# Two attention stages with layer norms and an expert mixture

A Trainium2 kernel in raw Bass, and a series of changes to it. Each change is traced through the code, then its result is given.

DVE normalises x in four units, PE transposes and projects it, ACT evacuates the queries and their first bf16 part, DVE splits off the other two parts, and SP stores the three to DRAM and reloads them as stacked rows. The first attention then runs over NQ = 32 blocks kappa. PE scores rows into ring banks 0 to 3, DVE reduces them to maxima, and the maxima are split, turned by PE and loaded by SP into `q_stack` as shift rows. PE then scores columns into banks 4 to 6, ACT takes the Exp into `probs`, PE multiplies by the values into bank 7 and ACT evacuates the result. Each engine runs its own program in order, and explicit counting semaphores order the engines and the DMAs against each other.

## The inputs

The reference program's inputs, by name, type and shape:

~~~text
L0_attn_queries: float32 [8, 512, 128]
L0_attn_keys: float32 [1, 512, 128]
L0_attn_values: float32 [1, 512, 128]
L0_attn_Wq_w: float32 [128, 128]
L0_attn_Wq_b: float32 [128]
L0_attn_Wk_w: float32 [128, 128]
L0_attn_Wk_b: float32 [128]
L0_attn_Wv_w: float32 [128, 128]
L0_attn_Wv_b: float32 [128]
L0_ffn_in_proj_w: float32 [384, 128]
L0_ffn_in_proj_b: float32 [384]
L0_ffn_out_proj_w: float32 [128, 128]
L0_ffn_out_proj_b: float32 [128]
L0_ffn_ln1_g: float32 [128]
L0_ffn_ln1_b: float32 [128]
L0_ffn_ln2_g: float32 [128]
L0_ffn_ln2_b: float32 [128]
L0_ffn_wg: float32 [128, 8]
L0_ffn_w1: float32 [8, 128, 512]
L0_ffn_b1: float32 [8, 512]
L0_ffn_w2: float32 [8, 512, 128]
L0_ffn_b2: float32 [8, 128]
~~~

## The kernel

This version passes the check below. Parts that the changes do not touch are left out, as marked.

~~~python
import math
import numpy as np
P = 128
D = 128
B = 8
S = 512
G = S // P
NH, DH = 16, 8
NH2, HD2 = 4, 32
E, FF = 8, 512
E2 = E // 2
FC = FF // P
CAP = B * S // E
T = G * B
QB = 4
NQ = NH * B // QB
TC = S // P
PAIR = 2
BL = QB // PAIR
HALF = P // 2
PARTS = 3
PRODUCTS = [(0, 0), (1, 0), (2, 0), (0, 1), (1, 1), (0, 2)]
KROWS = DH * len(PRODUCTS)
SHIFT_ROW = KROWS
KALL = KROWS + PARTS
KPAD = 96
EPS = 1e-5
IT = NH // PAIR
NT = P // 16
QPG = 2
ACT_WEIGHS, POOL_SUMS = [0, 2, 4, 6], [0, 3, 5, 6]
DVE_WEIGHS = [b for b in range(B) if b not in ACT_WEIGHS]
DVE_SUMS = [b for b in range(B) if b not in POOL_SUMS]
def count(of, g, b):
    return len(of) * g + of.index(b) + 1
def four_back(g, b):
    return (g, b - 4) if b >= 4 else (g - 1, b + 4)
class Chain:
    def __init__(self, engine, sem):
        self.engine, self.sem, self.n = engine, sem, 0
    def done(self, ins):
        ins.then_inc(self.sem, 1)
        self.n += 1
        return ins
    def wait(self):
        self.engine.wait_ge(self.sem, self.n)
def build(nc, x, keys, values, wq, bq, wk, bk, wv, bv, win, bin_, wout, bout,
# ... lines 48 to 51 left out
    ALU, ACT, AX = mybir.AluOpType, mybir.ActivationFunctionType, mybir.AxisListType
    ADD, SUB, MUL, MAX = ALU.add, ALU.subtract, ALU.mult, ALU.max
    with ExitStack() as ctx:
        def sb(name, shape, dt=F32):
            return ctx.enter_context(nc.sbuf_tensor(name, shape, dt))
        def sem(name):
            return ctx.enter_context(nc.semaphore(name))
        q_dram = nc.dram_tensor("q_parts_dram", (PARTS, P, B * S), BF16, kind="Internal").ap()
        k_dram = nc.dram_tensor("k_rows_dram", (NH, KROWS, S), BF16, kind="Internal").ap()
        a_dram = nc.dram_tensor("attended_dram", (B, NH, DH + 1, S), F32, kind="Internal").ap()
        inv_dram = nc.dram_tensor("inverses_dram", (NH // G, S // D, B, D), F32, kind="Internal").ap()
        ps = ctx.enter_context(nc.psum_tensor("ps", [P, 8, 512], F32))
        X = sb("X", [P, G, B, D])
        XN = sb("XN", [P, G, B, D])
# ... lines 66 to 74 left out
        W = sb("W", [P, E, D])
# ... lines 76 to 102 left out
        INV = view(space1, 3072, [B, D])
        YT = view(space1, 0, [G, B, P])
        YT_tiles = view(space1, 0, [G, NT, B, 16])
        q_parts = view(space2, 0, [PARTS, B * S], BF16)
        QF, KF, VT = (view(space2, k * 2 * B * P, [2, NT, P]) for k in range(3))
        SE = view(space2, 0, [4, E, D])
        e_sum = view(space2, 4 * E * D, [len(DVE_SUMS), D])
        q_stack = view(space3, 0, [4, BL * S], BF16)
        EX = view(space3, 0, [QPG, 16, P])
# ... lines 112 to 115 left out
        ET = view(space4, 0, [QPG, 16, P])
        qf = [view(space5, 0, [S]), view(space5, S, [S]), view(space6, 0, [S]), view(space6, S, [S])]
        rest = view(space5, 1024, [2, S])
        v_heads = view(space5, 2048, [TC, NH, 32])
        OT = view(space5, 0, [G, B, P])
        kv_in = view(space6, 0, [2, TC, D])
        kvT = view(space6, 1024, [2, S])
        k_rest = view(space6, 2048, [2, S])
        k_parts = view(space6, 3072, [PARTS, S], BF16)
        A = view(space6, 0, [G, B, D])
        k_rows = view(space7, 0, [2, S], BF16)
        SM = view(space8, 0, [16, P])
# ... lines 128 to 132 left out
        neg_half = sb("neg_half", [P, B])
        v_tmp = sb("v_tmp", [P, TC, D])
        row_max = sb("row_max", [P, 2, QB * TC])
        max_rest = sb("max_rest", [P, 2, QB * TC])
        max_parts = sb("max_parts", [P, 2, PAIR, PARTS, BL * TC], BF16)
        max_turned = sb("max_turned", [PARTS * QB * TC, 2, P], BF16)
        attended = sb("attended", [P, 2, S])
        st6 = sb("st6", [P, B, 6])
        small = sb("small", [P, 5, B])
        SC = sb("SC", [P, 2 * G, 16, B])
        PC = sb("PC", [P, 2 * G, 16, B])
# ... lines 144 to 163 left out
        s_vset = sem("v_heads_set")
        s_ql = [sem(f"stack_loaded{j}") for j in range(4)]
        s_kl = [sem(f"k_rows_loaded{j}") for j in range(2)]
        s_full, s_free = sem("rows_scored"), sem("rows_reduced")
        s_split, s_shift = sem("max_split"), sem("shift_loaded")
        s_sc, s_pr = sem("columns_scored"), sem("probs_ready")
        s_pv, s_pve = sem("pv_ready"), sem("pv_evacuated")
        s_ast = [sem("attended_stored0"), sem("attended_stored1")]
        (s_al, s_dl, s_rc, s_rs, s_rb, s_r1, s_st, s_r2, s_n2, s_n2l, s_r3) = (sem(n) for n in
# ... lines 173 to 190 left out
        UNITS = [[(g, b) for g in gs for b in bs] for bs in (range(0, QB), range(QB, B)) for gs in (range(0, 2), range(2, 4))]
        x_tok = x.rearrange("b (g p) f -> g p b f", p=P)
        out_tok = out.rearrange("b (g p) f -> g p b f", p=P)
        def norm_variance(dve, ch, src, st6, small):
# ... lines 195 to 204 left out
            ch.done(dve.scalar_tensor_tensor(small[:, 4, :], diff, D / 4.0, diff, MUL, MUL))
            ch.done(dve.tensor_scalar(mean, mean, 0.5, None, MUL))
            ch.wait()
            ch.done(dve.tensor_tensor(var, var, small[:, 4, :], ADD))
            ch.wait()
            dve.tensor_scalar(var, var, 1.0 / D, EPS, MUL, ADD).then_inc(s_var, 1)
        def norm_invert(dve, ch, k, small):
            dve.wait_ge(s_sd, k + 1)
            ch.done(dve.reciprocal(small[:, 3, :], small[:, 2, :]))
            ch.wait()
        def norm_apply(dve, src, dst, small, which=range(B)):
            for b in which:
                ins = dve.tensor_scalar(dst(b), src(b), small[:, 0, b:b + 1], small[:, 3, b:b + 1], SUB, MUL)
            return ins
        def norm(dve, ch, k, src, dst):
            norm_variance(dve, ch, src, st6, small)
            norm_invert(dve, ch, k, small)
            return norm_apply(dve, src, dst, small)
        def tiles(t, g):
            return lambda b: t[:, g, b, :]
        LAST1, LAST2, NORM4 = G + 1, G + 2, 2 * G + 2
        LN1 = [G] + [G + 2 + g for g in range(1, G)]
        NORM = 8
        def root(act, k, small=small):
            act.wait_ge(s_var, k + 1)
            act.activation(small[:, 2, :], small[:, 2, :], ACT.Sqrt).then_inc(s_sd, 1)
        q_bank = lambda b: b if b < QB else 6 + b % 2
        def project_q(act, b):
            act.wait_ge(s_qp, b + 1)
            if b >= QB:
                act.wait_ge(s_qs, b - QB + 1)
            act.activation(qf[b % QB], ps[:, q_bank(b), :], ACT.Relu, bias=bias_col[:, 0:1])
            act.activation(q_parts[:, 0, b * S:(b + 1) * S], ps[:, q_bank(b), :], ACT.Relu,
                           bias=bias_col[:, 0:1]).then_inc(s_qe, 1)
        W1T_BANK, W_BANK, C_BANK = 6, 5, 4
        def turn_b1(pe):
            for c in range(FC):
                mm = pe.transpose(ps[:, C_BANK, c * E:(c + 1) * E], b1_sb[:, c * P:(c + 1) * P], ident[0:E, 0:E])
            mm.then_inc(s_b1t, 1)
        def fold_weights(pe, r):
            pe.wait_ge(s_w12[r], 32)
            def turn_w1(e):
                if e >= 2:
                    pe.wait_ge(s_w1c, e - 1)
                for c in range(FC):
                    mm = pe.transpose(ps[:, W1T_BANK + e % 2, c * P:(c + 1) * P],
                                      w1_sb[r][:, e % E2, c * P:(c + 1) * P], ident[:])
                mm.then_inc(s_w1t, 1)
            turn_w1(E2 * r)
            pe.wait_ge(s_b1c, 1)
            for j in range(E2):
# ... lines 256 to 258 left out
                pe.wait_ge(s_w1c, e + 1)
                if j == 0 and r:
                    pe.wait_ge(s_Wc, r)
                for c in range(FC):
# ... lines 263 to 266 left out
                for j in range(E2):
                    mm = pe.matmul(ps[32 * j:32 * j + 32, C_BANK, P * (1 + r):P * (2 + r)], b1T[:, c, E2 * r + j, :],
                                   w2_sb[r][j][:, c, :], start=(c == 0), stop=(c == FC - 1))
            mm.then_inc(s_bw, 1)
        def copy_weights(act, r):
            if r == 0:
                act.wait_ge(s_b1t, 1)
                act.wait_ge(s_const, 5)
                act.copy(b1T[:].rearrange("p c e z -> p (c e) z")[:, :, 0:1],
                         ps[:, C_BANK, 0:FC * E].rearrange("p (k o) -> p k o", o=1)).then_inc(s_b1c, 1)
            for e in range(E2 * r, E2 * r + E2):
                act.wait_ge(s_w1t, e + 1)
                if e >= 2:
                    act.wait_ge(s_wu, e - 1)
                act.copy(w1T[:, e % 2], ps[:, W1T_BANK + e % 2, :]).then_inc(s_w1c, 1)
                if e == 2:
                    root(act, 3)
        def copy_folded(act, r):
            act.wait_ge(s_wu, E2 * (r + 1))
            act.copy(W[:, E2 * r:E2 * r + E2].rearrange("p e d -> p (e d)"), ps[:, W_BANK, :]).then_inc(s_Wc, 1)
        def bcast(row, k):
            return row.rearrange("p (o f) -> p o f", o=1).broadcast_to([P, k, D])
        def back_end_sp(sp):
            for g in range(G):
                if g < G - 1:
                    sp.wait_ge(s_y2, g + 1)
                else:
                    sp.wait_ge(s_y2l, 1)
                sp.dma_start(out_tok[g], A[:, g]).then_inc(s_out, 16)
            sp.wait_ge(s_out, 16 * G)
        def pool_norm(pool, ch, src, dst):
# ... lines 298 to 303 left out
            ch.done(pool.tensor_tensor(square, diff, diff, MUL))
            ch.done(pool.tensor_scalar(mean, mean, 0.5, None, MUL))
            ch.wait()
            ch.done(pool.tensor_scalar(square, square, D / 4.0, None, MUL))
            ch.wait()
            ch.done(pool.tensor_tensor(var, var, square, ADD))
# ... lines 310 to 318 left out
        def pool_divide(pool, ch, g):
            pool.wait_ge(s_al, 64 * (g + 1))
            pool.wait_ge(s_rb, 64 * (g + 1))
            ch.done(pool.tensor_tensor(A[:, g], A[:, g], INV, MUL))
            ch.wait()
            pool.tensor_tensor(A[:, g], A[:, g], XN[:, g], ADD).then_inc(s_r1, 1)
        def pool_residual(pool, ch, g):
            pool.wait_ge(s_st, 2 * g + 1)
            ch.done(pool_norm(pool, ch, A[:, g], A[:, g]))
            ch.wait()
            pool.tensor_tensor(X[:, g], X[:, g], A[:, g], ADD).then_inc(s_r2, 1)
        def pool_input(pool, ch, g):
            pool.wait_ge(s_st, 2 * g + 2)
            pool_norm(pool, ch, X[:, g], A[:, g]).then_inc(s_n2, 1)
            pool.wait_ge(s_n2, g + 1)
            pool.tensor_tensor(XN[:, g], A[:, g], bcast(rows[:, 4, :], B), ADD).then_inc(s_r3, 1)
        def dve_invert(dve, g):
            dve.wait_ge(s_dl, 64 * (g + 1))
            dve.reciprocal(den_sb[:], den_sb[:]).then_inc(s_rc, 1)
        def dve_statistics(dve, ready, g, src, tc):
            if tc == 0:
                dve.wait_ge(ready, g + 1)
            for b in (2 * tc, 2 * tc + 1):
                ins = dve.bn_stats(st6p[:, b, :], src[:, g, b, :])
            if tc == TC - 1:
                ins.then_inc(s_st, 1)
        def back_end_pool(pool, ch):
# ... lines 346 to 368 left out
            def add_up(g, b):
                if b in DVE_WEIGHS:
                    pool.wait_ge(s_wd, count(DVE_WEIGHS, g, b))
                else:
                    pool.wait_ge(s_wa, count(ACT_WEIGHS, g, b))
                e = SE[:, b % 4]
# ... lines 375 to 381 left out
            def affine(g):
                pool.wait_ge(s_n4, g + 1)
                ch.done(pool.tensor_tensor(A[:, g], A[:, g], bcast(rows[:, 2, :], B), MUL))
                ch.wait()
                pool.tensor_tensor(A[:, g], A[:, g], bcast(rows[:, 3, :], B), ADD).then_inc(s_aff, 1)
            def last_residual(g):
                pool.wait_ge(s_n5, g + 1)
                pool.tensor_tensor(same(A[:, g]), same(A[:, g]), same(X[:, g]), ADD).then_inc(s_y2, 1)
            def group(g, norm4, norm5):
                for b in POOL_SUMS:
                    add_up(g, b)
                    if b == 5 and norm4 and g < G - 1:
                        affine(g - 1)
                if norm5:
                    last_residual(g - 2)
# ... lines 397 to 401 left out
        EXPERT_BANKS = [4, 6, 2, 0]
        def back_end_pe(pe):
            def turn(src, banks, done):
                for b in range(B):
                    mm = pe.transpose(ps[:, banks + b // 4, (b % 4) * P:(b % 4 + 1) * P], src[:, b, :], ident[:])
                mm.then_inc(done, 1)
            def turn_tokens(g, bank=4):
                if g < G - 1:
                    pe.wait_ge(s_n2, g + 1)
                else:
                    pe.wait_ge(s_n2l, 1)
                turn(A[:, g], bank, s_t)
# ... lines 414 to 437 left out
            def route(g, bank):
                pe.wait_ge(s_y1c, 2 * g + 2)
                for b in range(B):
                    mm = pe.matmul(ps[:, bank, b * E:(b + 1) * E], YT[:, g, b, :], wg_sb[:], start=True, stop=True)
                mm.then_inc(s_lg, 1)
            pe.wait_ge(s_rows, 16 * 6)
            pe.wait_ge(s_pve, NQ)
            pe.wait_ge(s_pr, NQ * 16)
            turn_tokens(0)
            turn_tokens(1, 0)
# ... lines 448 to 452 left out
            for q in range(2 * G):
                g, half = q // QPG, q % QPG
                for pair in range(2):
                    pe.wait_ge(s_ex, NH2 * q + 2 * (pair + 1))
                    if pair == 0 and q >= 1:
                        pe.wait_ge(s_ot, q)
# ... lines 459 to 492 left out
            def experts(t):
                bank = EXPERT_BANKS[t % 4]
                for half in range(2):
                    pe.matmul(ps[:, bank + half, :], ones_stack[:], c_stack[:, half * 512:half * 512 + 512],
                              start=True, stop=False)
                    mm = pe.matmul(ps[:, bank + half, :], YT[:, t // B, t % B, :],
                                   W[:].rearrange("p e d -> p (e d)")[:, half * 512:half * 512 + 512],
                                   start=False, stop=True)
                mm.then_inc(s_xp, 1)
# ... lines 502 to 527 left out
        def back_end_act(act):
            def copy_tokens(g, bank=4):
                act.wait_ge(s_t, g + 1)
                for half in range(2):
                    act.copy(YT_tiles[:, g, :, 4 * half:4 * half + 4, :].rearrange("p t b n -> p b t n"),
                             ps[:, bank + half, :].rearrange("p (b t n) -> p b t n", b=4, n=16)).then_inc(s_yt, 1)
            def project(g, between=None, bank=4):
                for j, dst, first in ((0, QF, bank + 2), (1, KF, bank)):
                    act.wait_ge(s_pj, 3 * g + j + 1)
                    act.activation(same(dst[:, g % 2]), ps[:, first:first + 2, :].rearrange("p a b -> p (a b)"),
                                   ACT.Identity, bias=bias_col[:, 3 + j:4 + j]).then_inc(s_qkv, 1)
                    if j == 0 and between:
                        between()
                act.wait_ge(s_pj, 3 * g + 3)
                act.copy(same(VT[:, g % 2]), ps[:, bank + 2:bank + 4, :].rearrange("p a b -> p (a b)")).then_inc(s_qkv, 1)
# ... lines 543 to 546 left out
            def copy_y1(g, bank):
                act.wait_ge(s_y1t, g + 1)
                for half in range(2):
                    act.copy(same(YT[:, g, 4 * half:4 * half + 4]), ps[:, bank + half, :]).then_inc(s_y1c, 1)
            def copy_logits(g, bank):
                act.wait_ge(s_lg, g + 1)
                act.copy(logits[:, g * B * E:(g + 1) * B * E], ps[:, bank, 0:B * E]).then_inc(s_lgc, 1)
            def softmax_exp(q):
                act.wait_ge(s_sub, q + 1)
                act.activation(PC[:, q].rearrange("p a b -> p (a b)"), SC[:, q].rearrange("p a b -> p (a b)"),
                               ACT.Exp, scale=1.0 / math.sqrt(HD2)).then_inc(s_e2, 1)
            softmax_exp(0)
            softmax_exp(1)
            for q in range(2 * G):
                g, half = q // QPG, q % QPG
                for pair in range(2):
                    act.wait_ge(s_ext, 2 * q + pair + 1)
                    act.copy(ET[:, half, 8 * pair:8 * pair + 8, :].rearrange("p a b -> p (a b)"),
                             ps[:, 4 + 2 * pair:6 + 2 * pair, :].rearrange("p a b -> p (a b)")).then_inc(s_et, 1)
                act.wait_ge(s_av, q + 1)
                for t in range(4):
# ... lines 568 to 607 left out
            def apply(g, ready, scale, done, which=range(B)):
                act.wait_ge(ready, g + 1)
                for b in which:
                    ins = act.activation(A[:, g, b, :], A[:, g, b, :], ACT.Identity, scale=scale[:, 3, b:b + 1],
                                         bias=scale[:, 4, b:b + 1])
                ins.then_inc(done, 1)
# ... lines 614 to 636 left out
        def back_end_dve(dve, ch):
# ... lines 638 to 648 left out
            def normalise(q):
                dve.wait_ge(s_e2, q + 1)
                ch.done(dve.tensor_reduce(sm2[:, q], PC[:, q], AX.X, ADD))
                ch.wait()
                ch.done(dve.reciprocal(sm2[:, q], sm2[:, q]))
                ch.wait()
                dve.tensor_tensor(PC[:, q], PC[:, q], sm2[:, q].rearrange("p (a o) -> p a o", o=1).broadcast_to([P, 16, B]),
                                  MUL).then_inc(s_soft, 1)
            def ln1(g, k):
                dve.wait_ge(s_op, g + 1)
                dve.tensor_tensor(same(A[:, g]), ps[:, 6:8, :].rearrange("p a b -> p (a b)"), same(XN[:, g]),
                                  ADD).then_inc(s_res, 1)
                dve.wait_ge(s_res, g + 1)
                return norm(dve, ch, k, tiles(A, g), tiles(A, g))
# ... lines 663 to 671 left out
            ch.wait()
            norm(dve, ch, LAST2, tiles(X, last), tiles(A, last)).then_inc(s_n2l, 1)
            for g in range(2, G):
                for half in range(QPG):
# ... lines 676 to 695 left out
            L = logits[:].rearrange("p (t e) -> p t e", e=E)
# ... lines 697 to 742 left out
            def sum_up(g, b):
                if b in DVE_WEIGHS:
                    dve.wait_ge(s_wd, count(DVE_WEIGHS, g, b))
                else:
                    dve.wait_ge(s_wa, count(ACT_WEIGHS, g, b))
                ch.done(dve.tensor_reduce(e_sum[:, DVE_SUMS.index(b)], SE[:, b % 4].rearrange("p e d -> p d e"), AX.X, ADD))
                ch.wait()
                dve.tensor_tensor(A[:, g, b, :], A[:, g, b, :], e_sum[:, DVE_SUMS.index(b)], ADD).then_inc(s_sv, 1)
            def shift(small):
                return dve.scalar_tensor_tensor(small[:, 4, :], small[:, 0, :], -1.0, small[:, 3, :], MUL, MUL)
            def variance4(g):
                dve.wait_ge(s_sp, len(POOL_SUMS) * (g + 1))
                dve.wait_ge(s_sv, len(DVE_SUMS) * (g + 1))
                if g >= 1:
                    dve.wait_ge(s_n4, g)
                norm_variance(dve, ch, tiles(A, g), st6, small)
            def scale4(g):
                norm_invert(dve, ch, NORM4 + 2 * g, small)
                shift(small).then_inc(s_i4, 1)
            def variance5(g, others_applied):
                dve.wait_ge(s_aff, g + 1)
                if others_applied:
                    dve.wait_ge(s_n5, g)
                norm_variance(dve, ch, tiles(A, g), st6p, smallp)
            def scale5(g):
                norm_invert(dve, ch, NORM4 + 2 * g + 1, smallp)
                shift(smallp).then_inc(s_i5, 1)
            def group(g, norm4, norm5, others_applied=False):
                for b in range(B):
                    tile(g, b)
                    if b - 1 in DVE_SUMS:
                        sum_up(g, b - 1)
                    if b == 1 and norm5:
                        variance5(g - 2, others_applied)
                    if b == 2 and norm4:
                        variance4(g - 1)
                    if b == 3 and norm5:
                        scale5(g - 2)
                    if b == 4 and norm4:
                        scale4(g - 1)
                if B - 1 in DVE_SUMS:
# ... lines 784 to 788 left out
            def affine(g):
                ch.done(dve.tensor_tensor(A[:, g], A[:, g], bcast(rows[:, 2, :], B), MUL))
                ch.wait()
                dve.tensor_tensor(A[:, g], A[:, g], bcast(rows[:, 3, :], B), ADD).then_inc(s_aff, 1)
# ... lines 793 to 811 left out
        def _(sp):
# ... lines 813 to 815 left out
            for j, row in enumerate((bq, bk, bv)):
                sp.dma_start(bias_col[:, j:j + 1], row.rearrange("(p o) -> p o", o=1)).then_inc(s_b, 16)
            sp.dma_start(bv_row[:], bv.rearrange("(o f) -> o f", o=1).broadcast_to([P, D])).then_inc(s_bc, 16)
            def load_weights(r):
                es = slice(E2 * r, E2 * r + E2)
                sp.dma_start(w1_sb[r], w1[es].rearrange("e p f -> p e f")).then_inc(s_w12[r], 16)
                if r == 0:
                    sp.dma_start(view(space4, E2 * FF, [E2, FC, D]),
                                 w2[es].rearrange("e (c p) d -> p e c d", p=P)).then_inc(s_w12[r], 16)
                else:
                    sp.dma_start(view(space3, 2048, [E2, FC, D]),
                                 w2[es].rearrange("e (c p) d -> p e c d", p=P)).then_inc(s_w12[r], 16)
            sp.dma_start(b1_sb[:], b1).then_inc(s_b1, 16)
            load_weights(0)
            for j in range(3):
                sp.dma_start(bias_col[:, 3 + j:4 + j], bin_[j * P:(j + 1) * P].rearrange("(p o) -> p o", o=1)).then_inc(s_bin, 16)
            load_weights(1)
            sp.wait_ge(s_ks, 1)
# ... lines 834 to 842 left out
            def store_q(half):
                sp.wait_ge(s_qs, QB * (half + 1))
                cols = slice(half * QB * S, (half + 1) * QB * S)
                sp.dma_start(q_dram[:, :, cols].rearrange("r p s -> p r s"), q_parts[:, :, cols]).then_inc(s_qst[half], 16)
            def load_stack(kappa):
                i, c = kappa // 4, kappa % 4
                buf = kappa % 4
                qs = slice(c * BL * S, (c + 1) * BL * S)
                for a in range(PAIR):
                    lo, r = (PAIR * i + a) * DH, HALF * a
                    for n in (3, 2, 1):
                        sp.dma_start(q_stack[r:r + n * DH, buf, :], q_dram[0:n, lo:lo + DH, qs]).then_inc(s_ql[buf], 16)
                        r += n * DH
            def load_keys(i):
                for a in range(PAIR):
                    sp.dma_start(k_rows[HALF * a:HALF * a + KROWS, i % 2, :], k_dram[PAIR * i + a]).then_inc(s_kl[i % 2], 16)
            def load_shift(kappa):
                for a in range(PAIR):
                    rows_a = slice(HALF * a + SHIFT_ROW, HALF * a + KALL)
                    turned = slice(PARTS * BL * TC * a, PARTS * BL * TC * (a + 1))
                    sp.dma_start(q_stack[rows_a, kappa % 4, :].rearrange("r (c s) -> r c s", s=P),
                                 max_turned[turned, kappa % 2, :]).then_inc(s_shift, 16)
            def store_attended(kappa):
                i, c = kappa // 4, kappa % 4
                for m in range(QB):
                    dst = a_dram[c * BL + m // PAIR, PAIR * i + m % PAIR]
                    sp.dma_start(dst, attended[32 * m:32 * m + DH + 1, kappa % 2, :]).then_inc(s_ast[kappa % 2], 16)
# ... lines 870 to 878 left out
            def store_inverses(g):
                sp.wait_ge(s_rc, g + 1)
                sp.dma_start(inv_dram.rearrange("h j b f -> (h j b) f"), den_sb[:]).then_inc(s_rs, 16)
            def load_inverses(g):
                sp.wait_ge(s_rs, 16 * (g + 1))
                for h in range(NH // G):
                    src = inv_dram[h:h + 1].rearrange("o j b f -> o j (b f)").broadcast_to([DH, S // D, B * D])
                    sp.dma_start(same(INV[32 * h:32 * h + 32]), src).then_inc(s_rb, 16)
            store_q(0)
            sp.wait_ge(s_kst, 16 * len(PRODUCTS))
            sp.wait_ge(s_const, 6)
            load_keys(0)
            sp.wait_ge(s_qst[0], 16)
            load_stack(0)
            load_stack(1)
            sp.wait_ge(s_free, 9)
            load_shift(0)
            store_q(1)
            sp.wait_ge(s_qst[1], 16)
            load_stack(2)
            sp.wait_ge(s_csplit, 1)
            c_rows = c_stack[0:PARTS, :].rearrange("q (r j d) -> q r j d", r=2, d=D)
            for j in range(E2):
                sp.dma_start(c_rows[:, :, j, :], c_parts[32 * j:32 * j + 1]).then_inc(s_cl, 16)
            def slot(kappa):
                if kappa + 3 < NQ:
                    if kappa:
                        sp.wait_ge(s_sc, 16 * kappa)
                    load_stack(kappa + 3)
                    if (kappa + 3) % 4 == 0:
                        load_keys((kappa + 3) // 4)
                if kappa:
                    sp.wait_ge(s_pve, kappa)
                    store_attended(kappa - 1)
                if kappa + 1 < NQ:
                    sp.wait_ge(s_free, 17 + 9 * kappa + (3 if kappa + 2 < NQ else 1))
                    load_shift(kappa + 1)
            for kappa in range(NQ):
                g, c = kappa // 8, kappa % 8
                if c == 1 and g:
                    load_attended(g - 1)
                if c == 2 and g:
                    store_inverses(g - 1)
                if c == 3 and g:
                    load_inverses(g - 1)
                slot(kappa)
            sp.wait_ge(s_pve, NQ)
            store_attended(NQ - 1)
            load_attended(G - 1)
# ... lines 928 to 931 left out
        def _(pool):
# ... lines 933 to 953 left out
            def split_max(count, par):
                pool.wait_ge(s_free, count)
                m, r = (t[:, par].rearrange("p (a c) -> p a c", a=PAIR) for t in (row_max, max_rest))
                parts = [max_parts[:, par, :, k, :] for k in range(PARTS)]
                ch.done(pool.tensor_copy(parts[0], m))
                ch.wait()
                ch.done(pool.tensor_tensor(r, m, parts[0], SUB))
                ch.wait()
                ch.done(pool.tensor_copy(parts[1], r))
                ch.wait()
                pool.tensor_tensor(parts[2], r, parts[1], SUB).then_inc(s_split, 1)
# ... lines 965 to 995 left out
        def ring(n):
            return ps[:, 2 * (n % 2):2 * (n % 2) + 2, :]
        col_bank = lambda u: 4 + u % 3
        PV = 7
        @block.tensor
        def _(pe):
# ... lines 1002 to 1007 left out
            for a in range(2):
                for c in range(TC):
                    mm = pe.transpose(ps[:, 6 + a, c * P:(c + 1) * P], kv_in[:, a, c, :], ident[:])
            mm.then_inc(s_kvt, 1)
            pe.wait_ge(s_wtc, 1)
            pe.wait_ge(s_kvtc, 1)
            pe.matmul(ps[:, 4, :], wT[:, 1, :], kvT[:, 0, :], start=True, stop=True).then_inc(s_kp, 1)
            for c in range(TC):
                mm = pe.matmul(ps[:, 5, c * P:(c + 1) * P], kvT[:, 1, c * P:(c + 1) * P], wT[:, 2, :],
                               start=True, stop=True)
            mm.then_inc(s_vp, 1)
            def turn_unit(u):
                pe.wait_ge(s_xn, u + 1)
                for g, b in UNITS[u]:
                    mm = pe.transpose(ps[:, b, g * P:(g + 1) * P], XN[:, g, b, :], ident[:])
                mm.then_inc(s_xt, 1)
            def turn_batch(b):
                pe.wait_ge(s_xn, 4)
                if b >= QB + 2:
                    pe.wait_ge(s_qe, b - 1)
                for g in range(G):
                    mm = pe.transpose(ps[:, q_bank(b), g * P:(g + 1) * P], XN[:, g, b, :], ident[:])
                mm.then_inc(s_xt, 1)
            def project_batch(b):
                pe.wait_ge(s_xtc, b + 1)
                pe.matmul(ps[:, q_bank(b), :], wT[:, 0, :], featT[:, b, :], start=True, stop=True).then_inc(s_qp, 1)
            turn_unit(0)
            turn_unit(1)
# ... lines 1036 to 1040 left out
            turn_b1(pe)
            fold_weights(pe, 0)
            def score_rows(n, kappa, item, waits):
                if waits is not None:
                    pe.wait_ge(s_free, waits)
                for a in range(PAIR):
                    rows_a = slice(HALF * a, HALF * a + KROWS)
                    mm = pe.matmul(ring(n)[:, a, :], q_stack[rows_a, kappa % 4, item * P:item * P + P],
                                   k_rows[rows_a, kappa // 4 % 2, :], start=True, stop=True)
                mm.then_inc(s_full, 1)
            def turn_max(n, par, waits, split):
                pe.wait_ge(s_free, waits)
                pe.wait_ge(s_split, split)
                dst = ps[0:PARTS * QB * TC, 2 * (n % 2), 0:P // 2].bitcast(BF16)
                pe.transpose(dst, max_parts[:, par].rearrange("p a r c -> p (a r c)"), ident16[:]).then_inc(s_full, 1)
            def score_columns(u):
                kappa, tc, m = u // (TC * QB), u // QB % TC, u % QB
                if u % (TC * QB) == 0:
                    pe.wait_ge(s_shift, 32 * (kappa + 1))
                if u >= 3:
                    pe.wait_ge(s_pr, u - 2)
                rows_a = slice(HALF * (m % PAIR), HALF * (m % PAIR) + KALL)
                b = m // PAIR
                pe.matmul(ps[:, col_bank(u), :], k_rows[rows_a, kappa // 4 % 2, tc * P:(tc + 1) * P],
                          q_stack[rows_a, kappa % 4, b * S:(b + 1) * S], start=True, stop=True).then_inc(s_sc, 1)
            def multiply_v(kappa, tc):
                for m in range(QB):
                    mm = pe.matmul(ps[32 * m:32 * m + 32, PV, :], v_heads[:, tc, PAIR * (kappa // 4) + m % PAIR, :],
                                   probs[:, tc % 2, m, :], start=(tc == 0), stop=(tc == TC - 1))
                if tc == TC - 1:
                    mm.then_inc(s_pv, 1)
            pe.wait_ge(s_Wc, 1)
            turn_batch(QB)
            pe.wait_ge(s_kl[0], 32)
            pe.wait_ge(s_ql[0], 96)
            pe.wait_ge(s_qe, QB)
            score_rows(0, 0, 0, None)
            score_rows(1, 0, 1, None)
            for b in range(QB, B):
                project_batch(b)
                if b + 1 < B:
                    turn_batch(b + 1)
                    for item in (2 * (b - QB) + 2, 2 * (b - QB) + 3):
                        score_rows(item, 0, item, item - 1)
            turn_max(8, 0, 7, 1)
            pe.wait_ge(s_qe, B)
            fold_weights(pe, 1)
            pe.wait_ge(s_ql[1], 96)
            n = 9
            for item in range(8):
                score_rows(n, 1, item, n - 1)
                n += 1
            assert n == 17
            pe.wait_ge(s_Wc, 2)
            pe.wait_ge(s_csum, 1)
            pe.wait_ge(s_vb, TC)
            for u in range(QB - 1):
                score_columns(u)
            def step(kappa, tc):
                n = 17 + 9 * kappa + 2 * tc + (1 if tc else 0)
                u = QB * (TC * kappa + tc)
                ahead, following = kappa + 2 < NQ, kappa + 1 < NQ
                more = following or tc < TC - 1
                score_columns(u + 3)
                if ahead:
                    if tc == 0:
                        pe.wait_ge(s_ql[(kappa + 2) % 4], 96 * ((kappa + 2) // 4 + 1))
                        if (kappa + 2) % 4 == 0:
                            i = (kappa + 2) // 4
                            pe.wait_ge(s_kl[i % 2], 32 * (i // 2 + 1))
                    score_rows(n, kappa + 2, 2 * tc, n - 1)
                if more:
                    score_columns(u + 4)
                    score_columns(u + 5)
                if ahead:
                    score_rows(n + 1, kappa + 2, 2 * tc + 1, n)
                if more:
                    score_columns(u + 6)
                if tc == 0 and following:
                    last = n + 2 if ahead else n
                    turn_max(last, (kappa + 1) % 2, last - 1, kappa + 2)
                if tc == 0 and kappa:
                    pe.wait_ge(s_pve, kappa)
                pe.wait_ge(s_pr, u + 4)
                multiply_v(kappa, tc)
            for kappa in range(NQ):
                for tc in range(TC):
                    step(kappa, tc)
            back_end_pe(pe)
        @block.scalar
        def _(act):
            w_row = [wq, wk, wv]
            for j in range(3):
                act.dma_start(w_in[:, j, :], w_row[j]).then_inc(s_w, 16)
            act.dma_start(kv_in[:, 0], keys.rearrange("o (c p) f -> p (o c) f", p=P)).then_inc(s_kv, 16)
            act.dma_start(kv_in[:, 1], values.rearrange("o (c p) f -> p (o c) f", p=P)).then_inc(s_kv, 16)
            act.dma_start(w_in[:, 3:6, :], win.rearrange("(j p) f -> p j f", p=P)).then_inc(s_w, 16)
            act.dma_start(w_in[:, 6, :], wout).then_inc(s_w, 16)
            root(act, 0)
            act.wait_ge(s_wt, 1)
            act.copy(wT[:].rearrange("p j f -> p (j f)"),
                     ps[:, 4:6, :].rearrange("p a b -> p (a b)")[:, 0:7 * P]).then_inc(s_wtc, 1)
            act.wait_ge(s_kvt, 1)
            act.copy(kvT, ps[:, 6:8, :]).then_inc(s_kvtc, 1)
            root(act, 1)
            act.wait_ge(s_b, 16 * 3)
            act.wait_ge(s_kp, 1)
            act.activation(k_rest[:, 0], ps[:, 4, :], ACT.Relu, bias=bias_col[:, 1:2]).then_inc(s_kpe, 1)
            def copy_batch(b):
                act.wait_ge(s_xt, 2 if b < QB else b - 1)
                act.copy(featT[:, b], ps[:, q_bank(b), :]).then_inc(s_xtc, 1)
            for b in range(QB):
                copy_batch(b)
                if b:
                    project_q(act, b - 1)
            project_q(act, QB - 1)
            root(act, 2)
            copy_weights(act, 0)
            copy_folded(act, 0)
            copy_batch(QB)
            for b in range(QB, B):
                if b + 1 < B:
                    copy_batch(b + 1)
                project_q(act, b)
            copy_weights(act, 1)
            copy_folded(act, 1)
            act.wait_ge(s_bin, 16 * 3)
            def exps(kappa, tc):
                for m in range(QB):
                    u = 16 * kappa + 4 * tc + m
                    act.wait_ge(s_sc, u + 1)
                    act.activation(probs[:, tc % 2, m, :], ps[:, col_bank(u), :], ACT.Exp,
                                   scale=1.0 / math.sqrt(DH)).then_inc(s_pr, 1)
            exps(0, 0)
            for kappa in range(NQ):
                for tc in range(1, TC):
                    exps(kappa, tc)
                if kappa + 1 < NQ:
                    exps(kappa + 1, 0)
                act.wait_ge(s_pv, kappa + 1)
                if kappa >= 2:
                    act.wait_ge(s_ast[kappa % 2], 64 * (kappa // 2))
                act.copy(attended[:, kappa % 2, :], ps[:, PV, :]).then_inc(s_pve, 1)
            back_end_act(act)
        @block.vector
        def _(dve):
            ch = Chain(dve, s_dc)
            def norm_unit(u):
                dve.wait_ge(s_x[u], 32)
                at = lambda t: lambda j: t[:, UNITS[u][j][0], UNITS[u][j][1], :]
                norm(dve, ch, u, at(X), at(XN)).then_inc(s_xn, 1)
# ... lines 1192 to 1202 left out
            dve.wait_ge(s_bc, 16)
            dve.tensor_tensor(v_tmp[:], ps[:, 5, :].rearrange("p (c f) -> p c f", c=TC),
                              bv_row[:].rearrange("p (o f) -> p o f", o=1).broadcast_to([P, TC, D]), ADD).then_inc(s_vpe, 1)
            def split_q(b):
                cols = slice(b * S, (b + 1) * S)
                dve.wait_ge(s_qe, b + 1)
                ch.done(dve.tensor_tensor(rest[:, b % 2], qf[b % QB], q_parts[:, 0, cols], SUB))
                ch.wait()
                ch.done(dve.tensor_copy(q_parts[:, 1, cols], rest[:, b % 2]))
                ch.wait()
                dve.tensor_tensor(q_parts[:, 2, cols], rest[:, b % 2], q_parts[:, 1, cols], SUB).then_inc(s_qs, 1)
            for b in range(QB):
                split_q(b)
            norm_unit(2)
            norm_unit(3)
            dve.wait_ge(s_vpe, 1)
            dve.wait_ge(s_vset, 2)
            for c in range(TC):
                dve.tensor_scalar(v_heads[:, c, :, 0:DH], v_tmp[:, c, :].rearrange("p (h d) -> p h d", d=DH),
                                  0.0, None, MAX).then_inc(s_vb, 1)
            def reduce_rows(n, par, item):
                dve.wait_ge(s_full, n + 1)
                dve.tensor_reduce(row_max[:, par].rearrange("p (a c) -> p a c", a=PAIR)[:, :, item], ring(n), AX.X,
                                  MAX).then_inc(s_free, 1)
            def copy_turned(n, par):
                dve.wait_ge(s_full, n + 1)
                src = ps[0:PARTS * QB * TC, 2 * (n % 2), 0:P // 2].bitcast(BF16)
                dve.tensor_copy(max_turned[:, par, :], src).then_inc(s_free, 1)
            for item in range(8):
                reduce_rows(item, 0, item)
            split_q(QB)
            copy_turned(8, 0)
            for b in range(QB + 1, B):
                split_q(b)
            dve.wait_ge(s_bw, 2)
            dve.wait_ge(s_b2, 16 * E2)
            dve.tensor_tensor(c_row[:], ps[:, C_BANK, P:3 * P].rearrange("p (r d) -> p r d", d=D), b2_sb[:],
                              ADD).then_inc(s_csum, 1)
            for item in range(8):
                reduce_rows(9 + item, 1, item)
            def slot(kappa, between):
                n = 17 + 9 * kappa
                for tc in range(TC):
                    if kappa + 2 < NQ:
                        if tc == 0:
                            dve.wait_ge(s_split, kappa + 1)
                        for pair in range(2):
                            reduce_rows(n, kappa % 2, 2 * tc + pair)
                            n += 1
                    if tc == 0 and kappa + 1 < NQ:
                        if kappa:
                            dve.wait_ge(s_shift, 32 * kappa)
                        copy_turned(n, (kappa + 1) % 2)
                        n += 1
                    between(tc)
            for kappa in range(NQ):
                g, c = kappa // 8, kappa % 8
                def between(tc):
                    if g and c == 1 and tc == 2:
                        dve_invert(dve, g - 1)
                    if g and c == 4:
                        dve_statistics(dve, s_r1, g - 1, A, tc)
                    if g and c == 6:
                        dve_statistics(dve, s_r2, g - 1, X, tc)
                slot(kappa, between)
            dve_invert(dve, G - 1)
            back_end_dve(dve, ch)
NAMES = ["L0_attn_queries", "L0_attn_keys", "L0_attn_values", "L0_attn_Wq_w", "L0_attn_Wq_b", "L0_attn_Wk_w",
# ... lines 1271 to 1273 left out
def kernel(**inputs):
# ... lines 1275 to 1279 left out
    for name in NAMES:
        a = np.ascontiguousarray(inputs[name])
        arrays[f"in_{name}"] = a
        args.append(nc.dram_tensor(f"in_{name}", a.shape, mybir.dt.from_np(a.dtype), kind="ExternalInput").ap())
    args.append(nc.dram_tensor("out_0", (B, S, D), mybir.dt.float32, kind="ExternalOutput").ap())
# ... lines 1285 to 1288 left out
~~~

## The check

Each version is built for the chip and then run in the instruction-level simulator with its race detector on. The run must end, and the outputs must be finite and agree with the reference within bounds. A version can fail by a data race (a PSUM bank conflict among them), a semaphore race, a deadlock, NaN or inf, wrong values, a read of memory that it has not written, or a refusal by the build. The simulator fills memory that was never written with NaN and refuses most reads of bytes that still belong to an earlier tile.

## Change 1, to the kernel above

~~~diff
--- before.py
+++ after.py
@@ -279,7 +279,7 @@
                 if e >= 2:
                     act.wait_ge(s_wu, e - 1)
                 act.copy(w1T[:, e % 2], ps[:, W1T_BANK + e % 2, :]).then_inc(s_w1c, 1)
-                if e == 2:
+                if e == 3:
                     root(act, 3)
         def copy_folded(act, r):
             act.wait_ge(s_wu, E2 * (r + 1))
@@ -1053,12 +1053,9 @@
                 pe.wait_ge(s_split, split)
                 dst = ps[0:PARTS * QB * TC, 2 * (n % 2), 0:P // 2].bitcast(BF16)
                 pe.transpose(dst, max_parts[:, par].rearrange("p a r c -> p (a r c)"), ident16[:]).then_inc(s_full, 1)
-            def score_columns(u):
-                kappa, tc, m = u // (TC * QB), u // QB % TC, u % QB
-                if u % (TC * QB) == 0:
-                    pe.wait_ge(s_shift, 32 * (kappa + 1))
-                if u >= 3:
-                    pe.wait_ge(s_pr, u - 2)
+            def score_columns(u, kappa, tc, m, waits):
+                if waits is not None:
+                    pe.wait_ge(s_pr, waits)
                 rows_a = slice(HALF * (m % PAIR), HALF * (m % PAIR) + KALL)
                 b = m // PAIR
                 pe.matmul(ps[:, col_bank(u), :], k_rows[rows_a, kappa // 4 % 2, tc * P:(tc + 1) * P],
@@ -1091,41 +1088,42 @@
                 score_rows(n, 1, item, n - 1)
                 n += 1
             assert n == 17
+            pe.wait_ge(s_shift, 32)
             pe.wait_ge(s_Wc, 2)
             pe.wait_ge(s_csum, 1)
             pe.wait_ge(s_vb, TC)
-            for u in range(QB - 1):
-                score_columns(u)
-            def step(kappa, tc):
-                n = 17 + 9 * kappa + 2 * tc + (1 if tc else 0)
-                u = QB * (TC * kappa + tc)
+            for m in range(QB):
+                score_columns(m, 0, 0, m, None if m < 3 else 1)
+            def slot(kappa):
+                n = 17 + 9 * kappa
                 ahead, following = kappa + 2 < NQ, kappa + 1 < NQ
-                more = following or tc < TC - 1
-                score_columns(u + 3)
-                if ahead:
-                    if tc == 0:
-                        pe.wait_ge(s_ql[(kappa + 2) % 4], 96 * ((kappa + 2) // 4 + 1))
-                        if (kappa + 2) % 4 == 0:
-                            i = (kappa + 2) // 4
-                            pe.wait_ge(s_kl[i % 2], 32 * (i // 2 + 1))
-                    score_rows(n, kappa + 2, 2 * tc, n - 1)
-                if more:
-                    score_columns(u + 4)
-                    score_columns(u + 5)
-                if ahead:
-                    score_rows(n + 1, kappa + 2, 2 * tc + 1, n)
-                if more:
-                    score_columns(u + 6)
-                if tc == 0 and following:
-                    last = n + 2 if ahead else n
-                    turn_max(last, (kappa + 1) % 2, last - 1, kappa + 2)
-                if tc == 0 and kappa:
-                    pe.wait_ge(s_pve, kappa)
-                pe.wait_ge(s_pr, u + 4)
-                multiply_v(kappa, tc)
+                for tc in range(TC):
+                    final = not following and tc == TC - 1
+                    for pair in range(2):
+                        if ahead:
+                            if tc == 0 and pair == 0:
+                                pe.wait_ge(s_ql[(kappa + 2) % 4], 96 * ((kappa + 2) // 4 + 1))
+                                if (kappa + 2) % 4 == 0:
+                                    i = (kappa + 2) // 4
+                                    pe.wait_ge(s_kl[i % 2], 32 * (i // 2 + 1))
+                            score_rows(n, kappa + 2, 2 * tc + pair, n - 1)
+                            n += 1
+                        if final:
+                            continue
+                        if tc == TC - 1 and pair == 0:
+                            pe.wait_ge(s_shift, 32 * (kappa + 2))
+                        for m in (2 * pair, 2 * pair + 1):
+                            u = 16 * kappa + 4 * (tc + 1) + m
+                            score_columns(u, kappa + 1 if tc == TC - 1 else kappa, (tc + 1) % TC, m, u - 2)
+                    if tc == 0 and following:
+                        turn_max(n, (kappa + 1) % 2, n - 1, kappa + 2)
+                        n += 1
+                    if tc == 0 and kappa:
+                        pe.wait_ge(s_pve, kappa)
+                    pe.wait_ge(s_pr, 16 * kappa + 4 * tc + 4)
+                    multiply_v(kappa, tc)
             for kappa in range(NQ):
-                for tc in range(TC):
-                    step(kappa, tc)
+                slot(kappa)
             back_end_pe(pe)
         @block.scalar
         def _(act):
~~~

The change rewrites the PE's step loop as slot(kappa), which scores a tc's four column tiles one tc ahead with explicit waits, and moves root(act, 3) to e == 3. Two things are to be checked: whether s_pr can reach u - 2 for each score_columns before multiply_v(kappa, tc) is issued, and whether the s_shift waits cover the first score_columns of every kappa.

col_bank(u) is 4 + u % 3, so tile u reuses the bank of tile u - 3, whose Exp is count u - 2 of s_pr. At a given tc the last tile is 16 * kappa + 4 * tc + 7 and awaits the Exp of the first tile of its own group, already scored. Where a next block exists, ACT waits for an s_pv of kappa + 1 only after exps(kappa + 1, 0), and those four tiles are scored in the tc == 3 pass, before multiply_v(kappa, 3). Each Exp group overwrites the `probs` half last read by the multiply_v two tc earlier, issued before the group's columns; the Trainium skill's TensorE page states that matmuls complete in program order.

load_shift adds 2 * 16 = 32. `pe.wait_ge(s_shift, 32)` covers block 0, and the wait for 32 * (kappa + 2) at tc == 3, pair 0, covers block kappa + 1. SP issues that load once the tc == 0 rows and turn_max are reduced, so it comes without later PE work.

e == 3 is the last copy of copy_weights(act, 0), and its waits are met by fold_weights(pe, 0), which PE runs before the s_xn wait of turn_batch(QB). So root(act, 3) is reached without norm_unit(3) and keeps its place before copy_batch(QB).

Verdict: it passes the check.

Result: the version passed the check.

## Change 2, to the kernel above

~~~diff
--- before.py
+++ after.py
@@ -233,8 +233,8 @@
             act.wait_ge(s_qp, b + 1)
             if b >= QB:
                 act.wait_ge(s_qs, b - QB + 1)
-            act.activation(qf[b % QB], ps[:, q_bank(b), :], ACT.Relu, bias=bias_col[:, 0:1])
-            act.activation(q_parts[:, 0, b * S:(b + 1) * S], ps[:, q_bank(b), :], ACT.Relu,
+            act.activation(qf[b % QB], ps[:, b % QB, :], ACT.Relu, bias=bias_col[:, 0:1])
+            act.activation(q_parts[:, 0, b * S:(b + 1) * S], ps[:, b % QB, :], ACT.Relu,
                            bias=bias_col[:, 0:1]).then_inc(s_qe, 1)
         W1T_BANK, W_BANK, C_BANK = 6, 5, 4
         def turn_b1(pe):
@@ -279,7 +279,7 @@
                 if e >= 2:
                     act.wait_ge(s_wu, e - 1)
                 act.copy(w1T[:, e % 2], ps[:, W1T_BANK + e % 2, :]).then_inc(s_w1c, 1)
-                if e == 2:
+                if e == 5:
                     root(act, 3)
         def copy_folded(act, r):
             act.wait_ge(s_wu, E2 * (r + 1))
~~~

The change makes project_q read bank b % QB of ps instead of q_bank(b), and moves root(act, 3) to e == 5. Two things are to be checked: whether project_batch(b) leaves its result in the bank project_q reads for every b, and whether norm_unit(3) gets the s_sd it needs before ACT's copy_batch(QB) waits on turn_batch(QB), which needs an s_xn of 4.

project_batch(b) writes `ps[:, q_bank(b), :]`. For b of 0 to 3 that is bank b, equal to b % QB. For b of 4 to 7 it is bank 6 or 7, while project_q now reads banks 0 to 3, which score_rows fills through ring(n). That is a fault, but project_q(4) stands behind copy_batch(QB) on ACT, and ACT does not get past that.

root(act, 3) at e == 5 lies in copy_weights(act, 1), which covers e of 4 to 7. ACT comes to it only after copy_weights(act, 0), copy_folded(act, 0) and copy_batch(QB). copy_batch(4) waits for an s_xt of 3: turn_unit(0) and turn_unit(1) give 2, and turn_batch(4) must give the third. On PE turn_batch(4) first runs `pe.wait_ge(s_xn, 4)`. The fourth s_xn ends norm_unit(3) on DVE, which stands in norm_invert at `dve.wait_ge(s_sd, k + 1)`, a count of 4. root(act, 3) raises that count, behind copy_batch(4).

ACT waits for PE, PE for DVE and DVE for ACT. No row is scored, so SP also stays at `sp.wait_ge(s_free, 9)`: a deadlock.

Verdict: it deadlocks.

Result: the version deadlocked.

~~~text
DeadlockException: Deadlock detected!
simulate(): machine quiescent with 28 timeline(s) still parked — deadlock:
  core 0 I-110: parked on SemWait { wait: SyncWait { sync_type: semaphore, id: 146, ant_name: Some("rows_reduced"), wait_mode: sem_ge_imm, wait_value: Some(9), wait_reg: None }, receive_overhead_ns: 0 }
  core 0 I-1490: parked on DeviceAcquire { device: Engine { engine: PE, component: WAIT_STAGE }, role: OTHER, parts: DeviceParts { mask: 65535, mode: 0 } }
  core 0 I-1490: parked on SemWait { wait: SyncWait { sync_type: semaphore, id: 127, ant_name: Some("x_normed"), wait_mode: sem_ge_imm, wait_value: Some(4), wait_reg: None }, receive_overhead_ns: 29 }
  core 0 I-1491: parked on DeviceAcquire { device: Engine { engine: PE, component: WAIT_STAGE }, role: OTHER, parts: DeviceParts { mask: 65535, mode: 0 } }
[cut]
~~~

## Change 3, on top of change 1

~~~diff
--- before.py
+++ after.py
@@ -279,7 +279,7 @@
                 if e >= 2:
                     act.wait_ge(s_wu, e - 1)
                 act.copy(w1T[:, e % 2], ps[:, W1T_BANK + e % 2, :]).then_inc(s_w1c, 1)
-                if e == 3:
+                if e == 2:
                     root(act, 3)
         def copy_folded(act, r):
             act.wait_ge(s_wu, E2 * (r + 1))
~~~

The change moves root(act, 3) inside copy_weights from after the w1T copy of e == 3 to after that of e == 2. Two things are to be checked: whether norm_unit(3) can raise s_var to 4 without the w1T copy of e == 3 that now follows, and whether small[:, 2, :] holds norm_unit(3)'s variance when root(act, 3) takes its square root.

On DVE norm_unit(3) follows split_q(0) to split_q(3) and norm_unit(2). These need an s_qe of 4, from project_q(0) to project_q(3), and an s_sd of 3, from root(act, 2); both stand before `copy_weights(act, 0)` on ACT. norm_unit(3) itself adds the load wait `dve.wait_ge(s_x[u], 32)`. The copy of e == 3 raises s_w1c to 4, which PE awaits in fold_weights. So s_var reaches 4 without that copy. After the root ACT goes on to e == 3, where turn_w1(3) needed an s_w1c of only 2, already given by the copies of e == 0 and e == 1.

The last instruction of norm_variance scales `var` and carries the s_var increment. root(act, 3) waits for a count of 4, takes `small[:, 2, :]` in place and raises s_sd to 4. Meanwhile DVE stands in norm_invert at `dve.wait_ge(s_sd, k + 1)`, a count of 4, and only then takes the reciprocal of `small[:, 2, :]`. norm_unit(2) is finished with `small` earlier in the same queue. The square root is of the fourth unit's variance, ahead of copy_batch(QB), which through turn_batch(QB) needs an s_xn of 4.

Verdict: it passes the check.

Result: the version passed the check.

## Change 4, to the kernel above

~~~diff
--- before.py
+++ after.py
@@ -1228,18 +1228,20 @@
                 dve.wait_ge(s_full, n + 1)
                 src = ps[0:PARTS * QB * TC, 2 * (n % 2), 0:P // 2].bitcast(BF16)
                 dve.tensor_copy(max_turned[:, par, :], src).then_inc(s_free, 1)
+            n = 0
             for item in range(8):
-                reduce_rows(item, 0, item)
-            split_q(QB)
-            copy_turned(8, 0)
-            for b in range(QB + 1, B):
-                split_q(b)
+                reduce_rows(n, 0, item)
+                n += 1
             dve.wait_ge(s_bw, 2)
             dve.wait_ge(s_b2, 16 * E2)
             dve.tensor_tensor(c_row[:], ps[:, C_BANK, P:3 * P].rearrange("p (r d) -> p r d", d=D), b2_sb[:],
                               ADD).then_inc(s_csum, 1)
             for item in range(8):
-                reduce_rows(9 + item, 1, item)
+                reduce_rows(n, 1, item)
+                n += 1
+                if item == 1:
+                    copy_turned(n, 0)
+                    n += 1
             def slot(kappa, between):
                 n = 17 + 9 * kappa
                 for tc in range(TC):
~~~

The change removes the DVE's split_q calls for batches 4 to 7, and places copy_turned after the second block's first two reduce_rows, with a running n. Two things are to be checked: whether the DVE's n for each ring read matches the PE's order of score_rows and turn_max(8, 0, 7, 1), and whether s_qs still reaches the 8 that store_q(1) awaits, with q_parts fully written.

PE issues score_rows 0 to 7, then turn_max(8, 0, 7, 1), then score_rows 9 to 16. DVE now runs reduce_rows(8, 1, 0) on ring entry 8, which is the transpose in bank 0, and copy_turned(10, 0) on ring entry 10, which is a score tile. The order does not match: the ninth s_free comes from a reduction, and the copy into `max_turned[:, 0, :]` gives the eleventh.

SP stands at `sp.wait_ge(s_free, 9)` and then issues load_shift(0), whose sources are `max_turned[turned, kappa % 2, :]` with kappa 0. Nine is met when reduce_rows(8, 1, 0) ends. DVE still has reduce_rows(9, 1, 1) before copy_turned(10, 0), and nothing holds the two DMAs back for them. They read half 0 before its first write.

s_qs is the second fault. split_q(0) to split_q(3) bring it to 4, so store_q(1) can never see 8, and parts 1 and 2 of `q_parts` stay unwritten for batches 4 to 7. On SP store_q(1) comes after load_shift(0), so the unwritten read of `max_turned` is met first.

Verdict: it reads memory that it has not written, or goes out of bounds.

Result: the version read memory that it had not written, or went out of bounds.

~~~text
RuntimeError: Attempt to read data for sbuf tensor max_turned (id: 47) accessed memory that's uninitialized
~~~
